# A change to a kernel

A Trainium2 kernel in raw Bass. Each change is traced through the code before it is run; then its result is given, and at the end why.

## The inputs

From the reference program:

~~~python
kernel_name = 'mk_seq_postln_d1_jaxref_r4_a4c088'
~~~

The reference program's inputs, by name, type and shape:

~~~text
L0_attn_hidden_states: float32 [2, 2048, 256]
L0_attn_w_qkv: float32 [1024, 256]
L0_attn_w_gated: float32 [512, 256]
L0_attn_w_proj: float32 [256, 512]
L0_attn_decay: float32 [8]
L0_ffn_w_gate: float32 [704, 256]
L0_ffn_w_up: float32 [704, 256]
L0_ffn_w_down: float32 [256, 704]
~~~

## The kernel

This version passes the check below. Parts that the changes do not touch are left out, as marked.

~~~python
from contextlib import ExitStack
import numpy as np
import concourse.bass as bass
from concourse import mybir
from concourse.alu_op_type import AluOpType as ALU
F32 = mybir.dt.float32
BF16 = mybir.dt.bfloat16
F32R = mybir.dt.float32r
U32 = mybir.dt.uint32
I32 = mybir.dt.int32
ACT = mybir.ActivationFunctionType
AX = mybir.AxisListType
P = 128
BATCH, SEQ, DM = 2, 2048, 256
QK, VD, HEADS = 256, 512, 8
DQ, DV = QK // HEADS, VD // HEADS
FF = 704
BLOCK = 16
KC = DM // P
CHUNKS = SEQ // P
TILES = BATCH * CHUNKS
PAIRS = QK // 2
GROUPS = 2
PER = HEADS // GROUPS
WIN = 2 * QK + 2 * VD
BANK = 512
GU = 2 * FF
GU_TILES = GU // P
VC = VD // P
FC = -(-FF // P)
F_AT = [min(P * c, FF - P) for c in range(FC)]
F_OLD = FC * P - FF
# ... lines 33 to 42 stand in the diff
PIECES = 2 * (LOOP_TO - LOOP_FROM)
W4 = GU_TILES * DM + KC * FF
PIECE = W4 // PIECES
assert PIECE * PIECES == W4 and PIECE % BLOCK == 0
NORMS = HEADS + 1
# ... lines 48 to 54 stand in the diff
    with ExitStack() as ctx:
        def sb(name, shape, dt=F32):
            return ctx.enter_context(nc.sbuf_tensor(name, shape, dt))
        def psum(name, shape):
            return ctx.enter_context(nc.psum_tensor(name, shape, F32))
        def sem(name):
            return ctx.enter_context(nc.semaphore(name))
        proj = psum("proj", [P, 3, BANK])
        turn = psum("turn", [P, BANK])
        score = psum("score", [P, 2, BANK])
        mixed = psum("mixed", [P, BANK])
        upd_y = psum("upd_y", [P, GROUPS * DV + DM])
# ... lines 67 to 71 left out
        w4 = sb("w4", [P, W4])
# ... lines 73 to 77 left out
        inv_count = sb("inv_count", [P, NORMS])
        shared = sb("shared", [P, 7 * HEADS * P])
        def views(buffer, *shapes):
            parts, at = [], 0
            for shape in shapes:
                size = int(np.prod(shape))
                axes = "abc"[:len(shape)]
                dims = dict(zip(axes, shape))
                flat = buffer[:, at:at + size]
                parts.append(flat if len(shape) == 1 else flat.rearrange(f"p ({' '.join(axes)}) -> p {' '.join(axes)}", **dims))
                at += size
            return parts
# ... lines 90 to 105 left out
        mean = sb("mean", [P, NORMS])
        msum = sb("msum", [P, NORMS])
        mdif = sb("mdif", [P, NORMS])
        m2 = sb("m2", [P, NORMS])
        var = sb("var", [P, NORMS])
        rstd = sb("rstd", [P, NORMS])
        rsq = sb("rsq", [P, NORMS])
        shift = sb("shift", [P, NORMS])
# ... lines 114 to 116 left out
        gatedT_lo = sb("gatedT_lo", [P, VC * P], F32R)
        wproj_hi = sb("wproj_hi", [P, VC, DM], F32R)
# ... lines 119 to 148 stand in the diff
        ld_xf = [sem("ld_xf0"), sem("ld_xf1")]
        ld_xt = [sem("ld_xt0"), sem("ld_xt1")]
        ld_tab = sem("ld_tab")
        stored = [sem("stored0"), sem("stored1")]
        zeroed = sem("zeroed")
        win_hi_ready, win_lo_ready = sem("win_hi_ready"), sem("win_lo_ready")
        pow_step = sem("pow_step")
        x_hi_ready, x_lo_ready = sem("x_hi_ready"), sem("x_lo_ready")
        qk_done, v_done, g_done = sem("qk_done"), sem("v_done"), sem("g_done")
        qk_copied, v_copied, gate_ready = sem("qk_copied"), sem("v_copied"), sem("gate_ready")
        cos_done, sin_done, rot_ready = sem("cos_done"), sem("sin_done"), sem("rot_ready")
        turned, qkT_ready, rowtile_done = sem("turned"), sem("qkT_ready"), sem("rowtile_done")
        scores_done, ret_ready = sem("scores_done"), sem("ret_ready")
# ... lines 162 to 171 left out
        xT_done, xq_hi_ready, xq_lo_ready = sem("xT_done"), sem("xq_hi_ready"), sem("xq_lo_ready")
        gu_done = [sem(f"gu{j}_done") for j in range(3)]
        silu_done = [sem("silu0_done"), sem("silu1_done")]
        h_done = [sem("h0_done"), sem("h1_done")]
        hT_done, hT_hi_ready, hT_lo_ready, z_done = sem("hT_done"), sem("hT_hi_ready"), sem("hT_lo_ready"), sem("z_done")
        resid2_done, stats2_done, pair_step = sem("resid2_done"), sem("stats2_done"), sem("pair_step")
        pair_ready, out_ready, xq_ready = sem("pair_ready"), sem("out_ready"), sem("xq_ready")
# ... lines 179 to 192 left out
        over_blocks = lambda t: t.rearrange("p (b e) -> p b e", e=BLOCK)
        spread = lambda t: t.unsqueeze(2).to_broadcast([P, t.shape[1], BLOCK])
        def need(eng, s, value):
            if not (isinstance(value, int) and value <= 0):
                eng.wait_ge(s, value)
# ... lines 198 to 217 left out
        def valid(n):
            return not isinstance(n, int) or 0 <= n < TILES
# ... lines 220 to 287 left out
        def _(act):
            for j in range(WIN // BANK):
                cols = slice(BANK * j, BANK * (j + 1))
                act.dma_start(raw[:, :, cols], w_in.rearrange("(c p) n -> p c n", p=P)[:, :, cols]).then_inc(ld_win[j], 16)
            def split_x(n, b):
                act.wait_ge(ld_xf[b], loads(n, b))
                need(act, g_done, n - 1)
                act.activation(x_hi[:, b], xf[:, b], ACT.Copy).then_inc(x_hi_ready, 1)
            def copy_gatedT(n):
# ... lines 297 to 299 left out
                act.activation(gatedT_hi[:], turn[:], ACT.Copy)
                act.activation(gatedT[:], turn[:], ACT.Copy).then_inc(gatedT_ready, 1)
            def copy_last_gatedT(n):
                act.wait_ge(gated_turned, n + 1)
                act.wait_ge(y_done, n)
                act.activation(gatedT_hi[:], turn[:], ACT.Copy).then_inc(gatedT_ready, 1)
            def copy_qk(n):
                act.wait_ge(qk_done, n + 1)
# ... lines 308 to 316 stand in the diff
                need(act, qd_ready, n)
                act.activation(qkT[:].rearrange("p c t -> p (c t)"), turn[:], ACT.Copy).then_inc(qkT_ready, 1)
            def copy_v(n, b):
                act.wait_ge(v_done, n + 1)
                need(act, upd_done, n - 1)
                act.activation(vs[:, b], proj[:, 1], ACT.Copy).then_inc(v_copied, 1)
# ... lines 323 to 326 left out
            def normalise_heads(n):
                act.wait_ge(joint_ready, n + 1)
                need(act, gated_ready, n)
                for k in range(HEADS):
                    cols = slice(DV * k, DV * (k + 1))
                    last = act.activation(normed[:, cols], mixed[:, cols], ACT.Identity, bias=shift[:, k:k + 1], scale=rstd[:, k:k + 1])
                last.then_inc(normed_done, 1)
            def scale_state(n, b):
# ... lines 335 to 338 left out
                for g in range(GROUPS):
                    last = act.activation(state_s[:, g], state[:, b, g], ACT.Identity, scale=dq[:, g, P - 1:P])
# ... lines 341 to 344 left out
            def place_state(n, b):
                act.wait_ge(state_summed, n + 1)
                act.wait_ge(out_done, n + 1)
                for j in range(PER):
                    rows = slice(DQ * j, DQ * (j + 1))
                    last = act.activation(state_bd[rows, b, :, DV * j:DV * (j + 1)], state[rows, b], ACT.Copy)
                last.then_inc(state_placed, 1)
            def body(n, b, piece):
# ... lines 353 to 367 left out
                    norm_x1(n - 3, 1 - b)
                if carried(n):
# ... lines 370 to 381 stand in the diff
                for group in weights(n, 1):
                    turn_weights(group)
# ... lines 384 to 386 left out
            for j in range(WIN // BANK):
                cols = slice(BANK * j, BANK * (j + 1))
                act.wait_ge(ld_win[j], 16)
                act.activation(win_hi[:, :, cols], raw[:, :, cols], ACT.Copy).then_inc(win_hi_ready, 1)
            split_x(1, 1)
            def turn_weights(group):
                act.wait_ge(w_turned, group + 1)
                if group < len(GU_GROUPS):
                    c, r, m = GU_GROUPS[group]
                    act.activation(wgu_hi[:, c, P * r:P * (r + m)], proj[:, group % 3, 0:P * m], ACT.Copy).then_inc(w_hi_ready, 1)
                    return
                c = 2 * (group - len(GU_GROUPS))
                src = proj[:, group % 3]
                old = DM if c + 2 == FC else BANK
                act.activation(wdown_hi[:, c:c + 2].rearrange("p c n -> p (c n)")[:, 0:old], src[:, 0:old], ACT.Copy).then_inc(w_hi_ready, 1)
                if old < BANK:
                    act.activation(wdown_hi[F_OLD:P, c + 1], src[F_OLD:P, old:BANK], ACT.Copy).then_inc(w_hi_ready, 1)
            def split_xq(n, b):
# ... lines 405 to 412 stand in the diff
                cols = (0, BANK) if part == 0 else (BANK, FF)
                act.activation(silu[:, cols[0]:cols[1]], proj[:, part, 0:cols[1] - cols[0]], ACT.Silu).then_inc(silu_done[part], 1)
            def split_h(n, b):
                act.wait_ge(hT_done, n + 1)
                need(act, z_done, n - 1)
                act.activation(hT_hi[:, b, 0:BANK], score[:, 0], ACT.Copy)
                act.activation(hT_hi[:, b, BANK:], score[:, 1, 0:FC * P - BANK], ACT.Copy).then_inc(hT_hi_ready, 1)
            def norm_out(n, b):
                act.wait_ge(pair_ready, n + 4 - b)
                need(act, stored[b], loads(n, b) - 16)
                act.activation(y_out[:, b], resid2_of(n, b), ACT.Identity, bias=pair["shift"][:, b:b + 1], scale=pair["rstd"][:, b:b + 1]).then_inc(out_ready, 1)
            def norm_last_x1(n, b):
                act.wait_ge(pair_ready, 2)
                act.activation(x1[:, n], resid[:, b], ACT.Identity, bias=pair["shift"][:, b:b + 1], scale=pair["rstd"][:, b:b + 1]).then_inc(x1_ready, 1)
            def ffn_body(n, b):
                if valid(n):
# ... lines 429 to 442 stand in the diff
                if isinstance(n, int) and n == LAST_PAIR:
                    for tile in (TILES - 2, TILES - 1):
                        norm_last_x1(tile, tile % 2)
            def finish(n):
                if n == 0:
                    copy_gatedT(TILES - 2)
# ... lines 449 to 459 stand in the diff
            dve.memset(powers[:], 0.0).then_inc(zeroed, 1)
            dve.memset(state[:], 0.0).then_inc(zeroed, 1)
            dve.memset(state_bd[:], 0.0).then_inc(zeroed, 1)
            dve.memset(stats[:], 1.0).then_inc(zeroed, 1)
            dve.memset(inv_count[:, 0:HEADS], 1.0 / DV).then_inc(zeroed, 1)
            dve.memset(inv_count[:, HEADS:NORMS], 1.0 / DM).then_inc(zeroed, 1)
# ... lines 466 to 469 left out
            m, steps = 1, 2
            while m < P:
                dve.wait_ge(pow_step, steps)
                dve.tensor_scalar(powers[:, P + 1 + m:P + 1 + 2 * m], powers[:, P + 1:P + 1 + m], powers[:, P + m:P + m + 1],
                                  None, ALU.mult).then_inc(pow_step, 1)
                m, steps = 2 * m, steps + 1
# ... lines 476 to 514 left out
            def mean_sums(st, t, step):
                dve.tensor_tensor(t["msum"][:], st[:, :, 1], st[:, :, 4], ALU.add)
                dve.tensor_tensor(t["mdif"][:], st[:, :, 1], st[:, :, 4], ALU.subtract)
                dve.tensor_tensor(t["m2"][:], st[:, :, 2], st[:, :, 5], ALU.add).then_inc(step, 1)
            def mean_parts(counts, t, step, done):
                dve.wait_ge(step, done + 1)
                dve.tensor_scalar(t["mean"][:], t["msum"][:], 0.5, None, ALU.mult)
                dve.scalar_tensor_tensor(t["rsq"][:], t["mdif"][:], 0.25, t["mdif"][:], ALU.mult, ALU.mult)
                dve.tensor_tensor(t["m2"][:], t["m2"][:], counts, ALU.mult).then_inc(step, 1)
            def variance(t, step, done):
                dve.wait_ge(step, done + 2)
                dve.scalar_tensor_tensor(t["var"][:], t["rsq"][:], EPS, t["m2"][:], ALU.add, ALU.add).then_inc(step, 1)
            def guess_shift(t, step, done):
                dve.wait_ge(step, done + 3)
                dve.tensor_scalar(t["rstd"][:].bitcast(U32), t["var"][:].bitcast(U32), 1, None, ALU.logical_shift_right).then_inc(step, 1)
            def guess(t, step, done):
                dve.wait_ge(step, done + 4)
                dve.tensor_scalar(t["rstd"][:].bitcast(I32), t["rstd"][:].bitcast(I32), -1.0, float(RSQRT_GUESS), ALU.mult, ALU.add).then_inc(step, 1)
            def newton_square(k, t, step, done):
                dve.wait_ge(step, done + 3 * k + 5)
                dve.tensor_tensor(t["rsq"][:], t["rstd"][:], t["rstd"][:], ALU.mult).then_inc(step, 1)
            def newton_product(k, t, step, done):
                dve.wait_ge(step, done + 3 * k + 6)
                dve.scalar_tensor_tensor(t["rsq"][:], t["rsq"][:], -0.5, t["var"][:], ALU.mult, ALU.mult).then_inc(step, 1)
            def newton_update(k, t, step, done):
                dve.wait_ge(step, done + 3 * k + 7)
                dve.scalar_tensor_tensor(t["rstd"][:], t["rsq"][:], 1.5, t["rstd"][:], ALU.add, ALU.mult).then_inc(step, 1)
            def newton(k, t, step, done):
                newton_square(k, t, step, done)
                newton_product(k, t, step, done)
                newton_update(k, t, step, done)
            joint = {"msum": msum, "mdif": mdif, "m2": m2, "mean": mean, "var": var, "rstd": rstd, "rsq": rsq}
# ... lines 547 to 551 left out
            def joint_shift(n):
                dve.wait_ge(joint_step, NORM_STEPS * (n + 1))
                dve.scalar_tensor_tensor(shift[:], mean[:], -1.0, rstd[:], ALU.mult, ALU.mult).then_inc(joint_ready, 1)
# ... lines 555 to 573 stand in the diff
                t = (joint, joint_step, NORM_STEPS * (n - 1))
                if heads:
                    head_stats(n - 1)
                    joint_free(n - 1)
                    mean_sums(stats, joint, joint_step)
                    mean_parts(inv_count[:], *t)
                    variance(*t)
                if x:
                    block_scale(x_fp4, n - 4, x_scales[:, n - 4])
                if heads:
# ... lines 584 to 590 stand in the diff
                    joint_shift(n - 1)
                if carried(n - 1):
# ... lines 593 to 596 left out
                if x:
                    block_unit(x_fp4, x1[:, n - 4], n - 4, b)
                if valid(n):
# ... lines 600 to 607 stand in the diff
                    dve.wait_ge(x1_ready, n - 2)
                if valid(n - 2) and valid(n):
# ... lines 610 to 624 stand in the diff
                if isinstance(n, int) and n == 2 * LOOP_FROM - 1:
                    dve.wait_ge(ld_w4, 32)
# ... lines 627 to 630 left out
            for j in range(WIN // BANK):
                cols = slice(BANK * j, BANK * (j + 1))
                dve.wait_ge(win_hi_ready, j + 1)
                dve.tensor_tensor(win_lo[:, :, cols], raw[:, :, cols], win_hi[:, :, cols].bitcast(F32), ALU.subtract).then_inc(win_lo_ready, 1)
            def turn_weights(group):
                dve.wait_ge(w_hi_ready, group + 1 + (group == W_GROUPS - 1))
                if group < len(GU_GROUPS):
                    c, r, m = GU_GROUPS[group]
                    cols = slice(P * r, P * (r + m))
# ... lines 640 to 643 left out
                src = proj[:, group % 3]
                old = DM if c + 2 == FC else BANK
                flat = lambda t: t[:, c:c + 2].rearrange("p c n -> p (c n)")[:, 0:old]
                last = dve.tensor_tensor(flat(wdown_lo), src[:, 0:old], flat(wdown_hi).bitcast(F32), ALU.subtract)
                if old < BANK:
                    dve.tensor_tensor(wdown_lo[F_OLD:P, c + 1], src[F_OLD:P, old:BANK], wdown_hi[F_OLD:P, c + 1].bitcast(F32), ALU.subtract)
                    for part in (wdown_hi, wdown_lo):
                        last = dve.memset(part[0:F_OLD, c + 1].bitcast(F32), 0.0)
# ... lines 652 to 656 left out
            def split_h1(n, b):
                dve.tensor_tensor(hT_lo[:, b, BANK:], score[:, 1, 0:FC * P - BANK], hT_hi[:, b, BANK:].bitcast(F32),
                                  ALU.subtract).then_inc(hT_lo_ready, 1)
            def add_out(n, b):
# ... lines 661 to 665 left out
                dve.tensor_tensor(resid2_of(n, b), z_of(n), x1[:, n], ALU.add).then_inc(resid2_done, 1)
            def out_stats(n, b):
                dve.wait_ge(resid2_done, n + 1)
                dve.bn_stats(stats2[:, b], resid2_of(n, b)).then_inc(stats2_done, 1)
# ... lines 670 to 697 stand in the diff
                need(dve, h_fp4["step"], FP4_STEPS * n)
                dve.tensor_tensor(h[:, 0:U1], proj[:, 1, G1:BANK], silu[:, 0:U1], ALU.mult).then_inc(h_done[0], 1)
            def gate_up1(n):
                dve.wait_ge(gu_done[2], n + 1)
                dve.tensor_tensor(h[:, U1:FF], proj[:, 2, 0:FF - U1], silu[:, U1:FF], ALU.mult).then_inc(h_done[1], 1)
            def apply_gate(n, b):
                dve.wait_ge(normed_done, n + 1)
                dve.wait_ge(gate_ready, n + 1)
                dve.tensor_tensor(gated[:, b], normed[:], gate[:, b], ALU.mult).then_inc(gated_ready, 1)
            def split_gated(n):
# ... lines 708 to 717 stand in the diff
            def ffn_body(n, b):
                last_pair = isinstance(n, int) and n == LAST_PAIR
# ... lines 720 to 727 stand in the diff
                elif early and not (isinstance(n, int) and n == TILES + 3):
                    add_out(n - 5, 1 - b)
                if valid(n - 3) and not quant:
# ... lines 731 to 738 stand in the diff
                if last_pair:
                    last_stats(TILES - 1, 1)
                elif norm:
                    out_stats(n - 5, 1 - b)
                if quant:
                    block_scale(h_fp4, n - 1, h_fp4["scale"][:, 1 - b])
                if x is not None:
# ... lines 746 to 758 stand in the diff
                    block_unit(h_fp4, h[:], n - 1, 1 - b)
# ... lines 760 to 798 stand in the diff
                elif n == 1:
                    apply_gate(TILES - 1, (TILES - 1) % 2)
                elif n == 2:
                    add_resid(TILES - 2, 0)
                    round_x1(TILES - 4, 0)
                elif n == 3:
                    last_stats(TILES - 2, 0)
                elif n == 4:
                    round_x1(TILES - 3, 1)
                elif n == 5:
                    round_x1(TILES - 2, 0)
                elif n == 6:
                    round_x1(TILES - 1, 1)
            both_loops(dve, body, ffn_body, finish)
        @block.gpsimd
        def _(pool):
            def rotate_sin(n, b):
# ... lines 816 to 818 left out
                for w in range(2):
                    last = pool.tensor_tensor(qk_sin[:, w], qk[:, w], tab[:, 1, w].unsqueeze(1).to_broadcast([P, 2, PAIRS]), ALU.mult)
                last.then_inc(sin_done, 1)
            def decay_k(n, b):
# ... lines 823 to 825 left out
                for g in range(GROUPS):
                    last = pool.tensor_tensor(kd[:, P * g:P * (g + 1)].rearrange("p (j d) -> p j d", d=DQ),
                                              rot[:, b, QK + P * g:QK + P * (g + 1)].rearrange("p (j d) -> p j d", d=DQ),
                                              weight[:, g].unsqueeze(2).to_broadcast([P, PER, DQ]), ALU.mult)
                last.then_inc(kd_ready, 1)
            def decay_q(n):
# ... lines 832 to 835 left out
                pool.tensor_tensor(qdT[:], qkT[:, 0:GROUPS], dq[:], ALU.mult).then_inc(qd_ready, 1)
            def split_gated(n):
                pool.wait_ge(gatedT_ready, n + 1)
                need(pool, y_done, n)
                pool.tensor_tensor(gatedT_lo[:], gatedT[:], gatedT_hi[:].bitcast(F32), ALU.subtract).then_inc(gatedT_lo_ready, 1)
            def apply_gate(n, b):
                pool.wait_ge(normed_done, n + 1)
# ... lines 843 to 868 stand in the diff
                if in_turn(n - 2):
                    split_gated(n - 2)
# ... lines 871 to 874 left out
                if valid(n - 1):
# ... lines 876 to 905 stand in the diff
            both_loops(pool, body, ffn_body, finish)
        @block.tensor
        def _(pe):
            def accumulate(dst, parts):
                for k, (lhs, rhs) in enumerate(parts):
                    last = pe.matmul(dst, lhs, rhs, start=k == 0, stop=k == len(parts) - 1)
                return last
            def wide(dst, lhs_hi, lhs_lo, rhs_hi, rhs_lo, cols):
                return accumulate(dst, [(lhs[:, c], rhs[:, c, cols]) for lhs, rhs in
                                        ((lhs_hi, rhs_hi), (lhs_hi, rhs_lo), (lhs_lo, rhs_hi)) for c in range(KC)])
            def project(n, b, part, done):
# ... lines 917 to 949 left out
            def mix(n, b):
# ... lines 951 to 957 left out
                for k in range(HEADS):
                    last = pe.matmul(mixed[:, DV * k:DV * (k + 1)], ret[:, slot(k)], vs[:, b, DV * k:DV * (k + 1)],
                                     start=False, stop=k == HEADS - 1, skip_group_check=True)
                last.then_inc(out_done, 1)
            def update(n, b):
# ... lines 963 to 966 left out
                for g in range(GROUPS):
                    for j in range(PER):
                        k = PER * g + j
                        last = pe.matmul(upd[DQ * j:DQ * (j + 1), g], kd[:, DQ * k:DQ * (k + 1)], vs[:, b, DV * k:DV * (k + 1)],
                                         start=True, stop=True)
                last.then_inc(upd_done, 1)
# ... lines 973 to 979 stand in the diff
            def project_out(n):
# ... lines 981 to 987 left out
            def body(n, b, piece):
# ... lines 989 to 1013 left out
            def turn_weights(group):
# ... lines 1015 to 1019 left out
                if group < len(GU_GROUPS):
                    c, r, count = GU_GROUPS[group]
                    for m in range(count):
                        last = pe.transpose(proj[:, group % 3, P * m:P * (m + 1)], w4_gu[:, r + m, P * c:P * (c + 1)], ident[:])
                else:
                    c = 2 * (group - len(GU_GROUPS))
                    for m in range(2):
                        for r in range(KC):
                            last = pe.transpose(proj[:, group % 3, DM * m + P * r:DM * m + P * (r + 1)],
                                                w4_down[:, r, F_AT[c + m]:F_AT[c + m] + P], ident[:])
                last.then_inc(w_turned, 1)
            def gate_up(n, b, j):
                lo, width = GU_COLS[j]
                if j == 0:
                    pe.wait_ge(xq_lo_ready, n + 1)
                    if isinstance(n, int) and n == 0:
                        pe.wait_ge(w_lo_ready, W_GROUPS)
                need(pe, silu_done[0] if j == 0 else h_done[0] if j == 1 else h_done[1], n)
                wide(proj[:, j, 0:width], xq_hi[:, b], xq_lo[:, b], wgu_hi, wgu_lo, slice(lo, lo + width)).then_inc(gu_done[j], 1)
            def turn_h(n, b):
                pe.wait_ge(h_fp4["ready"], n + 1)
                need(pe, hT_lo_ready, n)
                for c in range(FC):
                    last = pe.transpose(score[:, c // 4, P * (c % 4):P * (c % 4 + 1)], hq[:, b, F_AT[c]:F_AT[c] + P], ident[:])
                last.then_inc(hT_done, 1)
            def turn_xq(n, b):
# ... lines 1046 to 1052 stand in the diff
            def down(n, b):
                pe.wait_ge(hT_lo_ready, n + 1)
# ... lines 1055 to 1081 left out
    pair = np.arange(PAIRS, dtype=np.float64)
# ... lines 1083 to 1086 left out
    scale = scale_vec[None, :] ** (pos[:, None].astype(np.float64) / 512.0)
    by = (scale * DQ ** -0.5, 1.0 / scale)
    return np.stack([np.stack([f(angle) * s for s in by], 1) for f in (np.cos, np.sin)], 1).astype(np.float32)
def kernel(L0_attn_hidden_states, L0_attn_w_qkv, L0_attn_w_gated, L0_attn_w_proj, L0_attn_decay,
# ... lines 1091 to 1110 left out
    pow_dram = nc.dram_tensor("pow_dram", (HEADS, P, POW_PITCH), F32, kind="Internal").ap()
# ... lines 1112 to 1115 left out
~~~

## The check

Each version is built for the chip and then run in the instruction-level simulator with its race detector on. The run must end, and the outputs must be finite and agree with the reference within bounds. A version can fail by a data race, a semaphore race, a deadlock, NaN or inf, wrong values, a read of memory that it has not written, or a refusal by the build. The simulator fills memory that was never written with NaN and refuses most reads of bytes that still belong to an earlier tile.

## Change 1, to the kernel above

~~~diff
--- before.py
+++ after.py
@@ -33,10 +33,15 @@
 EPS = 1e-5
 FP4_MAX, SCALE_MIN = 6.0, 1e-12
 TIE_DOWN = 1.0 + 2.0 ** -22
-EXPONENT = 0x7F800000
-ROUNDER_BY, ROUNDER_FROM = 0.75 * 2.0 ** 22, 1.125 * 2.0 ** 22
-FP4_STEPS = 5
+SIZE_BY, SIZE_FROM = 2.0 ** 22, 1.5 * 2.0 ** 22
+FP4_STEPS = 4
 RSQRT_GUESS = 0x5F3759DF
+ROOT_A = (8.0 / 3.0) ** 0.2
+ROOT_GUESS = 0x5F1FFFF9
+ROOT_K = 0.703952253 / ROOT_A
+ROOT_C = 0.703952253 * 2.38924456 / ROOT_A
+ROOT_1 = -(10.0 / 3.0) / ROOT_A ** 2
+ROOT_2 = 5.0 / ROOT_A ** 4
 POW_STEPS = 2 + P.bit_length() - 1
 POW_PITCH = 264
 LOOP_FROM, LOOP_TO = 3, TILES // 2 - 1
@@ -48,7 +53,7 @@
 ZEROED = 6
 LAST_PAIR = 3
 NORM_STEPS = 14
-PAIR_STEPS = 12
+PAIR_STEPS = 10
 def slot(h):
     return 2 * (h % PER) + h // PER
 def retention_ffn(nc, x_tok, x_feat, w_in, w_proj, w_gu, w_down, decay, tables, eye, pow_dram, out):
@@ -119,30 +124,33 @@
         wproj_lo = sb("wproj_lo", [P, VC, DM], F32R)
         resid = sb("resid", [P, 2, DM])
         x1 = sb("x1", [P, TILES, DM])
-        def quantiser(name, cols, bufs, unit=None, rounder=None):
+        def quantiser(name, cols, bufs, unit=None, size=None):
             unit = sb(name + "_unit", [P, bufs, cols]) if unit is None else unit
-            rounder = sb(name + "_rounder", [P, bufs, cols]) if rounder is None else rounder
+            size = sb(name + "_size", [P, bufs, cols], BF16) if size is None else size
             return {"amax": sb(name + "_amax", [P, cols // BLOCK]), "inv": sb(name + "_inv", [P, cols // BLOCK]),
                     "scale": sb(name + "_scale", [P, bufs, cols // BLOCK]),
                     "unit": unit,
-                    "rounder": rounder,
-                    "step": sem(name + "_step"), "rounder_ready": sem(name + "_rounder_ready"),
+                    "size": size,
+                    "step": sem(name + "_step"), "sized": sem(name + "_sized"), "shifted": sem(name + "_shifted"),
                     "rounded": sem(name + "_rounded"), "ready": sem(name + "_ready"), "bufs": bufs}
         w_fp4 = quantiser("w", PIECE, 1)
+        w_steps = sb("w_steps", [P, PIECE], BF16)
         x_fp4 = quantiser("x", DM, 2)
         x_steps = sb("x_steps", [P, TILES, DM], BF16)
         x_scales = sb("x_scales", [P, TILES, DM // BLOCK])
         to_state = 2 * (2 * QK + 3 * VD)
-        silu, h, hq, resid2, y_out, _, h_unit, h_rounder, xqT = views(
-            shared, (FF,), (FF,), (2, FF), (2, DM), (2, DM), (to_state - 4 * FF - 4 * DM,), (2, FF), (2, FF), (DM,))
+        silu, h, hq, resid2, y_out, _, h_unit, h_packed = views(
+            shared, (FF,), (FF,), (2, FF), (2, DM), (2, DM), (to_state - 4 * FF - 4 * DM,), (2, FF), (2, FF))
+        h_steps, h_size = (h_packed[:, k].bitcast(BF16).rearrange("p (b k) -> p b k", k=FF) for k in range(2))
         (hT_hi, wdown_hi), (hT_lo, wdown_lo) = (
             views(w[:].rearrange("p c n -> p (c n)"), (2, FC * P), (FC, DM)) for w in (win_hi, win_lo))
-        h_fp4 = quantiser("h", FF, 2, h_unit, h_rounder)
+        h_fp4 = quantiser("h", FF, 2, h_unit, h_size)
         xq = sb("xq", [P, 2, DM])
         xq_hi = sb("xq_hi", [P, 2, KC, P], F32R)
         xq_lo = sb("xq_lo", [P, 2, KC, P], F32R)
         stats2 = sb("stats2", [P, 2, 6])
-        pair = {k: sb(k + "2", [P, 2]) for k in ("msum", "mdif", "m2", "mean", "var", "rstd", "rsq", "shift")}
+        moments2 = sb("moments2", [P, 2, 2])
+        pair = {k: sb(k + "2", [P, 2]) for k in ("var", "root", "rsq", "fine", "poly", "rstd", "shift")}
         ld_const, ld_proj, ld_w4, ld_decay = (sem(s) for s in ("ld_const", "ld_proj", "ld_w4", "ld_decay"))
         ld_win = [sem(f"ld_win{j}") for j in range(WIN // BANK)]
         pow_saved, ld_mask = sem("pow_saved"), sem("ld_mask")
@@ -308,9 +316,10 @@
                 need(act, cos_done, n)
                 need(act, sin_done, n)
                 act.activation(qk[:].rearrange("p a b j -> p (a b j)"), proj[:, 0], ACT.Copy).then_inc(qk_copied, 1)
-            def make_rounder(q, n, b):
+            def make_size(q, n, b):
                 act.wait_ge(q["step"], FP4_STEPS * (n + 1))
-                act.activation(q["rounder"][:, b], q["rounder"][:, b], ACT.Copy, bias=ROUNDER_FROM, scale=ROUNDER_BY).then_inc(q["rounder_ready"], 1)
+                need(act, q["rounded"], n + 1 - q["bufs"])
+                act.activation(q["size"][:, b], q["unit"][:, b], ACT.Abs, scale=SIZE_BY).then_inc(q["sized"], 1)
             def copy_qkT(n):
                 act.wait_ge(turned, n + 1)
                 need(act, scores_done, n)
@@ -370,12 +379,12 @@
                     scale_state(n, b)
                 if carried(n - 1):
                     place_state(n - 1, 1 - b)
+                if valid(n - 4) and valid(n):
+                    make_size(x_fp4, n - 4, b)
                 if valid(n + 1):
                     open_gate(n + 1, 1 - b)
-                if valid(n - 4):
-                    make_rounder(x_fp4, n - 4, b)
                 if piece is not None:
-                    make_rounder(w_fp4, piece, 0)
+                    make_size(w_fp4, piece, 0)
                 if isinstance(n, int) and n == 0:
                     act.wait_ge(ld_proj, 16)
                     act.activation(wproj_hi[:], wproj, ACT.Copy).then_inc(wproj_hi_ready, 1)
@@ -405,8 +414,7 @@
                 act.wait_ge(xT_done, n + 1)
                 need(act, gu_done[2], n - 1)
                 need(act, xq_lo_ready, n)
-                act.activation(xq_hi[:, b].rearrange("p c t -> p (c t)"), turn[:, 0:DM], ACT.Copy)
-                act.activation(xqT, turn[:, 0:DM], ACT.Copy).then_inc(xq_hi_ready, 1)
+                act.activation(xq_hi[:, b].rearrange("p c t -> p (c t)"), turn[:, 0:DM], ACT.Copy).then_inc(xq_hi_ready, 1)
             def open_ffn(n, part):
                 act.wait_ge(gu_done[part], n + 1)
                 need(act, h_done[1], n)
@@ -429,14 +437,14 @@
                     open_ffn(n, 0)
                 if valid(n + 1):
                     split_xq(n + 1, 1 - b)
+                if valid(n - 1):
+                    make_size(h_fp4, n - 1, 1 - b)
                 if valid(n - 3):
                     split_h(n - 3, 1 - b)
                 if valid(n):
                     open_ffn(n, 1)
                 if isinstance(n, int) and n == 1:
                     copy_last_gatedT(TILES - 1)
-                if valid(n - 1):
-                    make_rounder(h_fp4, n - 1, 1 - b)
                 if valid(n - 5) and b == 0:
                     norm_out(n - 6, 0)
                     norm_out(n - 5, 1)
@@ -449,11 +457,11 @@
                 elif n == 1:
                     normalise_heads(TILES - 1)
                     norm_x1(TILES - 3, (TILES - 3) % 2)
-                    make_rounder(x_fp4, TILES - 4, 0)
+                    make_size(x_fp4, TILES - 4, 0)
                 elif n == 3:
-                    make_rounder(x_fp4, TILES - 3, 1)
+                    make_size(x_fp4, TILES - 3, 1)
                 elif n >= 5:
-                    make_rounder(x_fp4, TILES - 7 + n, (TILES - 7 + n) % 2)
+                    make_size(x_fp4, TILES - 7 + n, (TILES - 7 + n) % 2)
             both_loops(act, body, ffn_body, finish)
         @block.vector
         def _(dve):
@@ -555,19 +563,25 @@
             def block_max(q, src, n):
                 dve.tensor_reduce(q["amax"][:], over_blocks(src), AX.X, ALU.max, apply_absolute_value=True).then_inc(q["step"], 1)
             def block_scale(q, n, scale):
-                need(dve, q["ready"], n + 1 - q["bufs"])
+                if q is not x_fp4:
+                    need(dve, q["ready"], n + 1 - q["bufs"])
                 dve.wait_ge(q["step"], FP4_STEPS * n + 1)
-                dve.tensor_scalar(scale, q["amax"][:], 1.0 / FP4_MAX, SCALE_MIN, ALU.mult, ALU.max)
-                dve.tensor_scalar(q["inv"][:], q["amax"][:], TIE_DOWN / FP4_MAX, SCALE_MIN * TIE_DOWN, ALU.mult, ALU.max).then_inc(q["step"], 1)
-            def block_inverse(q, n):
+                for dst in (scale, q["inv"][:]) if q is x_fp4 else (scale,):
+                    last = dve.tensor_scalar(dst, q["amax"][:], 1.0 / FP4_MAX, SCALE_MIN, ALU.mult, ALU.max)
+                last.then_inc(q["step"], 1)
+            def block_inverse(q, n, scale):
                 dve.wait_ge(q["step"], FP4_STEPS * n + 2)
-                dve.reciprocal(q["inv"][:], q["inv"][:]).then_inc(q["step"], 1)
+                dve.reciprocal(q["inv"][:], scale).then_inc(q["step"], 1)
             def block_unit(q, src, n, b):
                 dve.wait_ge(q["step"], FP4_STEPS * n + 3)
-                dve.tensor_tensor(over_blocks(q["unit"][:, b]), over_blocks(src), spread(q["inv"][:]), ALU.mult).then_inc(q["step"], 1)
-            def block_exponent(q, n, b):
-                dve.wait_ge(q["step"], FP4_STEPS * n + 4)
-                dve.tensor_scalar(q["rounder"][:, b].bitcast(U32), q["unit"][:, b].bitcast(U32), EXPONENT, None, ALU.bitwise_and).then_inc(q["step"], 1)
+                dve.scalar_tensor_tensor(over_blocks(q["unit"][:, b]), over_blocks(src), -1.0 / TIE_DOWN, spread(q["inv"][:]),
+                                         ALU.mult, ALU.mult).then_inc(q["step"], 1)
+            def block_shift(q, n, b):
+                dve.wait_ge(q["sized"], n + 1)
+                dve.scalar_tensor_tensor(q["unit"][:, b], q["size"][:, b], SIZE_FROM, q["unit"][:, b], ALU.max, ALU.add).then_inc(q["shifted"], 1)
+            def block_round(q, steps, n, b):
+                dve.wait_ge(q["shifted"], n + 1)
+                dve.scalar_tensor_tensor(steps, q["size"][:, b], SIZE_FROM, q["unit"][:, b], ALU.max, ALU.subtract).then_inc(q["rounded"], 1)
             def body(n, b, piece):
                 heads, x, w = valid(n - 1), valid(n - 4), piece is not None
                 w_src = w4[:, bass.ds(piece * PIECE, PIECE)] if w else None
@@ -584,7 +598,7 @@
                     guess_shift(*t)
                     guess(*t)
                 if x:
-                    block_inverse(x_fp4, n - 4)
+                    block_inverse(x_fp4, n - 4, x_fp4["inv"][:])
                 if heads:
                     for k in range(3):
                         newton(k, *t)
@@ -600,8 +614,6 @@
                     decay_scores(n)
                 for group in weights(n, 0):
                     turn_weights(group)
-                if x:
-                    block_exponent(x_fp4, n - 4, b)
                 if w:
                     block_max(w_fp4, w_src, piece)
                 if valid(n - 3) and valid(n):
@@ -610,15 +622,21 @@
                     add_resid(n - 2, b)
                 if w:
                     block_scale(w_fp4, piece, w_fp4["scale"][:, 0])
+                if x and valid(n):
+                    block_shift(x_fp4, n - 4, b)
+                if w:
+                    block_inverse(w_fp4, piece, w_fp4["scale"][:, 0])
+                if x and valid(n):
+                    block_round(x_fp4, x_steps[:, n - 4], n - 4, b)
+                if w:
+                    block_unit(w_fp4, w_src, piece, 0)
                 if valid(n - 3) and valid(n):
                     block_max(x_fp4, x1[:, n - 3], n - 3)
-                if w:
-                    block_inverse(w_fp4, piece)
                 if valid(n - 2) and valid(n):
                     resid_stats(n - 2, b)
                 if w:
-                    block_unit(w_fp4, w_src, piece, 0)
-                    block_exponent(w_fp4, piece, 0)
+                    block_shift(w_fp4, piece, 0)
+                    block_round(w_fp4, w_steps[:], piece, 0)
                 if isinstance(n, int) and n == 0:
                     dve.wait_ge(wproj_hi_ready, 1)
                     dve.tensor_tensor(wproj_lo[:], wproj, wproj_hi[:].bitcast(F32), ALU.subtract).then_inc(wproj_lo_ready, 1)
@@ -670,28 +688,49 @@
             def last_stats(n, b):
                 dve.wait_ge(resid_done, n + 1)
                 dve.bn_stats(stats2[:, b], resid[:, b]).then_inc(stats2_done, 1)
-            def pair_step_of(n):
-                return pair, pair_step, PAIR_STEPS // 2 * (n + 1)
-            carried_by = [1.0]
-            for _ in range(3):
-                carried_by.append(-2.0 * carried_by[-1] ** 3)
-            def pair_product(k, t, step, done):
-                dve.wait_ge(step, done + 2 * k + 5)
+            def pair_moments(n):
                 for b in range(2):
-                    of = slice(b, b + 1)
-                    last = dve.scalar_tensor_tensor(t["rsq"][:, of], t["var"][:, of], t["rstd"][:, of], t["rstd"][:, of], ALU.mult, ALU.mult)
-                last.then_inc(step, 1)
-            def pair_update(k, t, step, done):
-                dve.wait_ge(step, done + 2 * k + 6)
-                dve.scalar_tensor_tensor(t["rstd"][:], t["rsq"][:], -3.0 * carried_by[k] ** 2, t["rstd"][:], ALU.add, ALU.mult).then_inc(
-                    step, 2 if k == 2 else 1)
+                    last = dve.bn_aggr(moments2[:, b], stats2[:, b])
+                last.then_inc(pair_step, 1)
             def pair_free(n):
                 dve.wait_ge(stats2_done, n + 3)
                 need(dve, out_ready, n - 1)
-            def pair_shift(n):
-                dve.wait_ge(pair_step, PAIR_STEPS // 2 * (n + 3))
-                dve.scalar_tensor_tensor(pair["shift"][:], pair["mean"][:], -1.0 / carried_by[3], pair["rstd"][:], ALU.mult, ALU.mult)
-                dve.tensor_scalar(pair["rstd"][:], pair["rstd"][:], 1.0 / carried_by[3], None, ALU.mult).then_inc(pair_ready, 2)
+            def pair_done(n):
+                return PAIR_STEPS // 2 * (n + 1)
+            def pair_var(done):
+                dve.wait_ge(pair_step, done + 1)
+                dve.tensor_scalar(pair["var"][:], moments2[:, :, 1], EPS, None, ALU.add).then_inc(pair_step, 1)
+            def pair_guess(done):
+                dve.wait_ge(pair_step, done + 2)
+                dve.tensor_scalar(pair["root"][:].bitcast(I32), pair["var"][:].bitcast(I32), -0.5, float(ROOT_GUESS), ALU.mult, ALU.add).then_inc(pair_step, 1)
+            def pair_square(done):
+                dve.wait_ge(pair_step, done + 3)
+                dve.tensor_tensor(pair["rsq"][:], pair["root"][:], pair["root"][:], ALU.mult).then_inc(pair_step, 1)
+            def pair_product(done):
+                dve.wait_ge(pair_step, done + 4)
+                dve.scalar_tensor_tensor(pair["rsq"][:], pair["rsq"][:], -ROOT_K, pair["var"][:], ALU.mult, ALU.mult).then_inc(pair_step, 1)
+            def pair_fine(done):
+                dve.wait_ge(pair_step, done + 5)
+                dve.scalar_tensor_tensor(pair["fine"][:], pair["rsq"][:], ROOT_C, pair["root"][:], ALU.add, ALU.mult).then_inc(pair_step, 1)
+            def pair_fine_square(done):
+                dve.wait_ge(pair_step, done + 6)
+                dve.tensor_tensor(pair["rsq"][:], pair["fine"][:], pair["fine"][:], ALU.mult).then_inc(pair_step, 1)
+            def pair_fine_product(done):
+                dve.wait_ge(pair_step, done + 7)
+                dve.tensor_tensor(pair["rsq"][:], pair["rsq"][:], pair["var"][:], ALU.mult).then_inc(pair_step, 1)
+            def pair_poly(done):
+                dve.wait_ge(pair_step, done + 8)
+                dve.scalar_tensor_tensor(pair["poly"][:], pair["rsq"][:], ROOT_1, pair["rsq"][:], ALU.add, ALU.mult).then_inc(pair_step, 1)
+            def pair_root(done):
+                dve.wait_ge(pair_step, done + 9)
+                dve.scalar_tensor_tensor(pair["rstd"][:], pair["poly"][:], ROOT_2, pair["fine"][:], ALU.add, ALU.mult).then_inc(pair_step, 1)
+            def pair_shift(n, done):
+                dve.wait_ge(pair_step, done + 10)
+                dve.scalar_tensor_tensor(pair["shift"][:], moments2[:, :, 0], -1.0, pair["rstd"][:], ALU.mult, ALU.mult).then_inc(pair_ready, 2)
+            def split_xq(n, b):
+                dve.wait_ge(xq_hi_ready, n + 1)
+                dve.tensor_tensor(xq_lo[:, b].rearrange("p c t -> p (c t)"), turn[:, 0:DM],
+                                  xq_hi[:, b].rearrange("p c t -> p (c t)").bitcast(F32), ALU.subtract).then_inc(xq_lo_ready, 1)
             def gate_up0(n):
                 dve.wait_ge(silu_done[1], n + 1)
                 dve.wait_ge(gu_done[1], n + 1)
@@ -708,10 +747,8 @@
                 dve.wait_ge(gatedT_ready, n + 1)
                 dve.tensor_tensor(gatedT_lo[:], turn[:], gatedT_hi[:].bitcast(F32), ALU.subtract).then_inc(gatedT_lo_ready, 1)
             def round_x1(n, b):
-                dve.wait_ge(x_fp4["rounder_ready"], n + 1)
-                dve.tensor_tensor(x_fp4["unit"][:, b], x_fp4["unit"][:, b], x_fp4["rounder"][:, b], ALU.add).then_inc(x_fp4["rounded"], 1)
-                dve.wait_ge(x_fp4["rounded"], n + 1)
-                dve.tensor_tensor(x_steps[:, n], x_fp4["unit"][:, b], x_fp4["rounder"][:, b], ALU.subtract).then_inc(x_fp4["ready"], 1)
+                block_shift(x_fp4, n, b)
+                block_round(x_fp4, x_steps[:, n], n, b)
             def max_x1(n):
                 dve.wait_ge(x1_ready, n + 1)
                 block_max(x_fp4, x1[:, n], n)
@@ -720,8 +757,7 @@
                 out, quant, norm = valid(n - 5), valid(n - 1), last_pair or (valid(n - 5) and b == 0)
                 x = {2: TILES - 3, LAST_PAIR + 1: TILES - 2, LAST_PAIR + 2: TILES - 1}.get(n) if isinstance(n, int) else None
                 pair_end = -1 if last_pair else n - 5
-                if norm:
-                    pair_step_at = pair_step_of(pair_end)
+                done = pair_done(pair_end)
                 early = norm or (out and not quant)
                 if last_pair:
                     add_resid(TILES - 1, 1)
@@ -731,8 +767,8 @@
                     split_h0(n - 3, 1 - b)
                     split_h1(n - 3, 1 - b)
                 if quant:
-                    for done in h_done:
-                        dve.wait_ge(done, n)
+                    for at in h_done:
+                        dve.wait_ge(at, n)
                     block_max(h_fp4, h[:], n - 1)
                 if x is not None:
                     max_x1(x)
@@ -746,13 +782,12 @@
                     block_scale(x_fp4, x, x_scales[:, x])
                 if norm:
                     pair_free(pair_end)
-                    mean_sums(stats2, pair, pair_step)
                 if quant:
-                    block_inverse(h_fp4, n - 1)
+                    block_inverse(h_fp4, n - 1, h_fp4["scale"][:, 1 - b])
                 if x is not None:
-                    block_inverse(x_fp4, x)
+                    block_inverse(x_fp4, x, x_fp4["inv"][:])
                 if norm:
-                    mean_parts(inv_count[:, HEADS:NORMS].to_broadcast([P, 2]), *pair_step_at)
+                    pair_moments(pair_end)
                 if out and not early:
                     add_out(n - 5, 1 - b)
                 if quant:
@@ -760,39 +795,44 @@
                 if x is not None:
                     block_unit(x_fp4, x1[:, x], x, x % 2)
                 if norm:
-                    variance(*pair_step_at)
+                    pair_var(done)
                 elif out:
                     out_stats(n - 5, 1 - b)
-                if quant:
-                    block_exponent(h_fp4, n - 1, 1 - b)
-                if x is not None:
-                    block_exponent(x_fp4, x, x % 2)
                 if norm:
-                    guess_shift(*pair_step_at)
-                    guess(*pair_step_at)
-                    pair_product(0, *pair_step_at)
+                    pair_guess(done)
+                if valid(n + 1):
+                    split_xq(n + 1, 1 - b)
+                if norm:
+                    pair_square(done)
                 if isinstance(n, int) and n == 1:
                     split_gated(TILES - 1)
                 if valid(n):
                     gate_up0(n)
                 if norm:
-                    pair_update(0, *pair_step_at)
+                    pair_product(done)
                 if valid(n):
                     gate_up1(n)
                 if norm:
-                    pair_product(1, *pair_step_at)
+                    pair_fine(done)
+                if quant:
+                    block_shift(h_fp4, n - 1, 1 - b)
+                if norm:
+                    pair_fine_square(done)
+                if quant:
+                    need(dve, h_fp4["ready"], n - 2)
+                    block_round(h_fp4, h_steps[:, 1 - b], n - 1, 1 - b)
                 if valid(n - 3) and quant:
                     split_h0(n - 3, 1 - b)
                 if norm:
-                    pair_update(1, *pair_step_at)
+                    pair_fine_product(done)
                 if valid(n - 3) and quant:
                     split_h1(n - 3, 1 - b)
                 if isinstance(n, int) and n == TILES + 2:
                     add_out(TILES - 2, 0)
                 if norm:
-                    pair_product(2, *pair_step_at)
-                    pair_update(2, *pair_step_at)
-                    pair_shift(pair_end)
+                    pair_poly(done)
+                    pair_root(done)
+                    pair_shift(pair_end, done)
             def finish(n):
                 if n == 0:
                     body(TILES, 0, None)
@@ -843,26 +883,14 @@
                 pool.wait_ge(gate_ready, n + 1)
                 need(pool, gated_turned, n - 1)
                 pool.tensor_tensor(gated[:, b], normed[:], gate[:, b], ALU.mult).then_inc(gated_ready, 1)
-            def round_fp4(q, n, b):
-                pool.wait_ge(q["rounder_ready"], n + 1)
-                pool.tensor_tensor(q["unit"][:, b], q["unit"][:, b], q["rounder"][:, b], ALU.add).then_inc(q["rounded"], 1)
-                pool.wait_ge(q["rounded"], 2 * n + 1)
-                pool.tensor_tensor(q["unit"][:, b], q["unit"][:, b], q["rounder"][:, b], ALU.subtract).then_inc(q["rounded"], 1)
-            def rescale(q, dst, n, b):
-                pool.wait_ge(q["rounded"], 2 * n + 2)
-                pool.tensor_tensor(over_blocks(dst), over_blocks(q["unit"][:, b]), spread(q["scale"][:, b]), ALU.mult).then_inc(q["ready"], 1)
-            def round_x1(n, b):
-                pool.wait_ge(x_fp4["rounder_ready"], n + 1)
-                pool.tensor_tensor(x_fp4["unit"][:, b], x_fp4["unit"][:, b], x_fp4["rounder"][:, b], ALU.add).then_inc(x_fp4["rounded"], 1)
-                pool.wait_ge(x_fp4["rounded"], n + 1)
-                pool.tensor_tensor(x_steps[:, n], x_fp4["unit"][:, b], x_fp4["rounder"][:, b], ALU.subtract).then_inc(x_fp4["ready"], 1)
             def split_x(n, b):
                 pool.wait_ge(x_hi_ready, n + 1)
                 need(pool, g_done, n - 1)
                 pool.tensor_tensor(x_lo[:, b], xf[:, b], x_hi[:, b].bitcast(F32), ALU.subtract).then_inc(x_lo_ready, 1)
-            def round_w4(piece):
-                round_fp4(w_fp4, piece, 0)
-                rescale(w_fp4, w4[:, bass.ds(piece * PIECE, PIECE)], piece, 0)
+            def rescale_w4(piece):
+                pool.wait_ge(w_fp4["rounded"], piece + 1)
+                pool.tensor_tensor(over_blocks(w4[:, bass.ds(piece * PIECE, PIECE)]), over_blocks(w_steps[:]), spread(w_fp4["scale"][:, 0]),
+                                   ALU.mult).then_inc(w_fp4["ready"], 1)
             def body(n, b, piece):
                 if valid(n + 1):
                     rotate_sin(n + 1, 1 - b)
@@ -876,30 +904,23 @@
                     apply_gate(n - 1, 1 - b)
                 if carried(n):
                     decay_k(n, b)
-                if valid(n - 4):
-                    round_x1(n - 4, b)
                 if piece is not None:
-                    round_w4(piece)
+                    rescale_w4(piece)
             split_x(0, 0)
             split_x(1, 1)
             def rescale_x(n, b):
-                pool.wait_ge(x_fp4["ready"], n + 1)
+                pool.wait_ge(x_fp4["rounded"], n + 1)
                 need(pool, xT_done, n - 1)
                 pool.tensor_tensor(over_blocks(xq[:, b]), over_blocks(x_steps[:, n]), spread(x_scales[:, n]), ALU.mult).then_inc(xq_ready, 1)
-            def split_xq(n, b):
-                pool.wait_ge(xq_hi_ready, n + 1)
-                need(pool, gu_done[2], n - 1)
-                pool.tensor_tensor(xq_lo[:, b].rearrange("p c t -> p (c t)"), xqT,
-                                   xq_hi[:, b].rearrange("p c t -> p (c t)").bitcast(F32), ALU.subtract).then_inc(xq_lo_ready, 1)
+            def rescale_h(n, b):
+                need(pool, hT_done, n - 1)
+                pool.wait_ge(h_fp4["rounded"], n + 1)
+                pool.tensor_tensor(over_blocks(hq[:, b]), over_blocks(h_steps[:, b]), spread(h_fp4["scale"][:, b]), ALU.mult).then_inc(h_fp4["ready"], 1)
             def ffn_body(n, b):
                 if valid(n + 2):
                     rescale_x(n + 2, b)
-                if valid(n + 1):
-                    split_xq(n + 1, 1 - b)
                 if valid(n - 1):
-                    round_fp4(h_fp4, n - 1, 1 - b)
-                    need(pool, hT_done, n - 2)
-                    rescale(h_fp4, hq[:, 1 - b], n - 1, 1 - b)
+                    rescale_h(n - 1, 1 - b)
             def finish(n):
                 if n == 0:
                     split_gated(TILES - 2)
@@ -973,7 +994,7 @@
             def turn_gated(n, b):
                 pe.wait_ge(gated_ready, n + 1)
                 if isinstance(n, int) and n >= TILES - 2:
-                    pe.wait_ge(xq_hi_ready, 1 if n == TILES - 2 else 3)
+                    pe.wait_ge(xq_lo_ready, 1 if n == TILES - 2 else 3)
                 for c in range(VC):
                     last = pe.transpose(turn[:, P * c:P * (c + 1)], gated[:, b, P * c:P * (c + 1)], ident[:])
                 last.then_inc(gated_turned, 1)
@@ -1046,7 +1067,7 @@
                 pe.wait_ge(xq_ready, n + 1)
                 if isinstance(n, int) and n in (0, 1, 3):
                     pe.wait_ge(*{0: (qkT_ready, TILES), 1: (gatedT_ready, TILES - 1), 3: (gatedT_lo_ready, TILES)}[n])
-                need(pe, xq_hi_ready, n)
+                need(pe, xq_lo_ready, n)
                 for c in range(KC):
                     last = pe.transpose(turn[:, P * c:P * (c + 1)], xq[:, b, P * c:P * (c + 1)], ident[:])
                 last.then_inc(xT_done, 1)
~~~

### Trace

1. The diff, in order.
 - Constants: `FP4_STEPS` 5→4, `PAIR_STEPS` 12→10, `SIZE_*` and `ROOT_*` added.
 - `quantiser`: the fp32 `rounder` becomes a bf16 `size`; semaphores `sized`, `shifted`; new `w_steps`; `h_packed` split into `h_steps`/`h_size`; `xqT` gone; `moments2`.
 - ACT: `make_size` replaces `make_rounder` and moves earlier for x and h; `split_xq` loses its second copy.
 - DVE: quantiser steps, `block_shift`/`block_round`, the pair rsqrt chain, `split_xq` from PSUM `turn`.
 - Pool: rounding and `split_xq` removed, `rescale_h`, `rescale_w4`.
 - PE: two waits change from `xq_hi_ready` to `xq_lo_ready`.

2. Space and views. Is `shared` overrun? `to_state` = 2·(512+1536) = 4096. The views sum to 4096+2·704+2·704 = 6912 of 7168. `h_packed[:, k]` is 704 fp32, which is 1408 bf16, which is `[P,2,704]`. For w, `size` plus `w_steps` take the bytes of the old rounder; x shrinks. Fits.

3. Rounding arithmetic. `unit` = −x/(scale·TIE_DOWN), and the bf16 size is |u|·2^22. With M = max(size, 1.5·2^22), shift stores M+u and round gives M−(M+u), which is +x rounded.
 - |u| < 2: M lies in [1.5·2^22, 2^23), ulp 0.5. |u| in [2,4): ulp 1. [4,6]: ulp 2. These are the FP4 steps.
 - Does bf16 rounding of M break a binade edge? u = ±1.998 gives M = 2^23: 2^23−1.998 rounds to 2^23−2, and 2^23+1.998 to 2^23+2; both give 2. u = −2.005: 2^23−2.005 rounds to 2. At 3.995 M = 2^24 and the result is 4. At −4.01 M = 2^24, the sum rounds with ulp 1, again 4.
 - M is a multiple of 2^15, so it is exact in the grid. The factor 1/TIE_DOWN = 1−2^-22 keeps ties downward. The steps fit bf16.

4. Step counts. `block_max` 1, `block_scale` 2 (one increment on `last`), `block_inverse` 3, `block_unit` 4. The waits are 4n+1, +2, +3, and `make_size` waits `FP4_STEPS * (n + 1)`. Tile 0: 4; tile 28: 116. `gate_up0` waits 4n, hence `block_unit(h, n-1)` has finished with `h`. Agrees.

5. x buffers, with the `ready` wait dropped. May `block_scale` or `block_unit` overwrite live data?
 - `x_scales[:, n]` and `x_steps[:, n]` are per tile. `inv` was last read by `block_unit(n-1)`, whose increment 4n is covered by the wait on 4n+1.
 - `unit[b]` of tile n−2: ACT's read ended before `sized`, which `block_shift(n-2)` waited on.
 - `size[b]`: `need(act, q["rounded"], n + 1 - q["bufs"])` gives n−1, so tile n−2 is finished.

6. x tail. Body n = 31 handles tile 27. `body(TILES)` does scale, inverse and unit for 28 but no shift, as `valid(32)` is false. ACT `finish(1)` sizes 28, `finish(3)` 29, 5 and 6 size 30 and 31; DVE rounds 28 in `finish(2)`, 29, 30, 31 in 4, 5, 6. Each tile once, in order. `rescale_x` waits `rounded` n+1, and x's `ready` has no printed waiter left.

7. w. `make_size` waits `rounded` ≥ piece with one buffer. `block_scale` waits `ready` ≥ piece, so Pool has finished `w_steps` and `scale` of the previous piece. Pool writes `w4` only after `rounded` piece+1, after DVE's reads of `w_src`.

8. h. `block_scale` for tile n−1 waits `ready` ≥ n−2, as does the explicit `need` before `block_round`, so `h_steps[1-b]` and `scale[1-b]` of tile n−3 were read. `rescale_h` waits `hT_done` n−1 for `hq[b]`. ACT's first write into `h_size` follows `step`, which DVE raises, inheriting DVE's ordering.

9. `split_xq` from `turn`. Does PE overwrite the bank while DVE reads? `turn_xq(n)` waits `xq_lo_ready` n. `turn_gated(30)` waits 1, `turn_gated(31)` waits 3, `turn_xq(1)` waits `gatedT_ready` 31, `turn_xq(3)` waits `gatedT_lo_ready` 32. ACT's read ends before `xq_hi_ready`, so the two readers do not collide. `xq_lo[b]` lost Pool's `gu_done[2]` wait, but ACT waits `need(act, gu_done[2], n - 1)` before raising `xq_hi_ready`; closed through it. One PSUM operand, legal for VectorE.

10. Deadlock in the FFN. DVE now blocks in `split_xq(n+1)` before `gate_up0(n)`. PE's order is left out. Could `turn_xq(n+1)` stand behind `down(n-3)`? ACT's `split_h(n-3)` follows `split_xq(n+1)` in the old order too, so that placing would have hung the passing version. PE's `gate_up(n, j)` waits on tile n−1's `h_done`, not tile n's. ACT's earlier `make_size(h, n-1)` needs `block_unit`, which DVE issues before `split_xq`. At n = 1: `split_xq(2)` precedes `split_gated(31)`, and `turn_gated(31)` needs count 3 from exactly that; no cycle.

11. Deadlock in the main body. `block_shift(x, n-4)` waits on ACT past `norm_x1(n-3)`, `scale_state`, `place_state(n-1)`. DVE has already waited `x1_ready` n−2; `place_state` needs `out_done` n, which body n's head statistics for n−1 rest on; the state sum for n−1 sits earlier in DVE's body. `block_shift(w)` waits past `open_gate(n+1)`, a projection of the next tile. After it DVE's printed work in that body is only the w rounding and one-time splits. No printed cycle.

12. Pair chain. Increments: moments 1, var 2, guess 3, square 4, product 5, fine 6, fine square 7, fine product 8, poly 9, root 10. `pair_done(-1)` = 0, `pair_done(1)` = 10. Each wait matches; `pair_ready` gains 2, so tiles 0 and 1 wait 4. Algebra: fine = Y/A, r = s/A²; (r²+ROOT_1·r+ROOT_2)·fine = Y(s²−10s/3+5)/A⁵ with A⁵ = 8/3, the third-order rsqrt step. Reuse of `shift`/`rstd` after `norm_last_x1`: DVE's `max_x1(31)` waited `x1_ready` 32 at n = 5. `bn_aggr` over one six-value group gives mean and variance; its shape rule is not stated by the Trainium skill.

13. Forecast. No fault follows from the printed lines. The riskiest new access is DVE's read of `turn` in `split_xq`, closed by `need(pe, xq_lo_ready, n)` and the changed `turn_gated` wait. Residual doubt lies in the left-out PE order and in the builder's handling of `bn_aggr` and the bf16 views. A pass is expected.

Verdict before the run: it passes the check (chance of passing: 82 in 100).

### Result

The version passed the check.

## Why change 1 passed

A near version deadlocked:

~~~text
DeadlockException: Deadlock detected!
simulate(): machine quiescent with 29 timeline(s) still parked — deadlock:
  core 0 I-2663: parked on SemWait { wait: SyncWait { sync_type: semaphore, id: 162, ant_name: Some("normed_done"), wait_mode: sem_ge_reg, wait_value: None, wait_reg: Some("Pool_tmp_2631") }, receive_overhead_ns: 8 }
  core 0 I-3411: parked on SemWait { wait: SyncWait { sync_type: semaphore, id: 156, ant_name: Some("state_summed"), wait_mode: sem_ge_reg, wait_value: None, wait_reg: Some("PE_tmp_3347") }, receive_overhead_ns: 29 }
[cut]
~~~

From that version to this one:

~~~diff
--- before.py
+++ after.py
@@ -564,5 +564,6 @@
                 dve.tensor_reduce(q["amax"][:], over_blocks(src), AX.X, ALU.max, apply_absolute_value=True).then_inc(q["step"], 1)
             def block_scale(q, n, scale):
-                need(dve, q["ready"], n + 1 - q["bufs"])
+                if q is not x_fp4:
+                    need(dve, q["ready"], n + 1 - q["bufs"])
                 dve.wait_ge(q["step"], FP4_STEPS * n + 1)
                 for dst in (scale, q["inv"][:]) if q is x_fp4 else (scale,):
~~~

In this change nothing raises `x_fp4["ready"]` any more. The old x rounding ended with `.then_inc(x_fp4["ready"], 1)`. Now `block_round` raises `q["rounded"]`, and `rescale_x` waits on that and raises `xq_ready`. Only `rescale_w4` and `rescale_h` still raise a `ready`, for w and h.

The line that keeps this right is `if q is not x_fp4:` before `need(dve, q["ready"], n + 1 - q["bufs"])`. With two buffers, x tiles 0 and 1 would ask for −1 and 0, which pass at once. Tile 2 asks for 1, which never comes. Tile 2 is scaled in body 6, the first trip from `LOOP_FROM` 3, which fits the register waits in the message.

The near version lacks that guard, and its run deadlocked. In `body`, `block_scale(x_fp4, ...)` stands before `joint_shift(n - 1)`, so `joint_ready` stops, `normalise_heads` stops, and `normed_done` stays low. That is the Pool wait printed. The PE wait on `state_summed` is likely downstream too; its increment is not printed. The cut message does not name the Vector wait.

Dropping the wait is safe because `x_steps` and `x_scales` are per tile, and the two-buffer `unit` and `size` are held by `sized`, DVE's own waits on `step` (for the read of `unit` in `block_round`) and `need(act, q["rounded"], n + 1 - q["bufs"])`. The rule, that a semaphore with no increment never meets a positive wait, comes from the code.

The trace in hindsight. The forecast was right. Steps 5 and 6 decided it: the dropped wait exposes no overwrite, and "x's `ready` has no printed waiter left". Neither says that nothing raises it, which is why the guard is needed.

Step 5: to rest the reuse of `unit` on the next op starting after the pipe empties would be too strong; the skill page adds that an op not held starts earlier. The wait on `step` in `block_unit` covers the reuse there.

Step 10: "`gate_up(n, j)` waits on tile n−1's `h_done`" fails for j = 0, which waits `silu_done[0]` at n.

Step 10 rested on the left-out PE order; step 11's "sits earlier in DVE's body" was a guess at left-out lines. The result settles those doubts and `bn_aggr` for the checker, not for a chip (not run).

To carry over. When a change moves a completion signal from one semaphore to another, list every remaining wait on the old one, shared helpers included, and find its increment for each object passed in; then check that the buffers the old wait guarded, where they are reused, are held by another wait or an explicit drain.
